# A change to a kernel

A Trainium2 kernel in raw Bass. Each change is traced through the code before it is run; then its result is given, and at the end why.

## The inputs

From the reference program:

~~~python
kernel_name = 'mk_prb_d1_jaxref_r4_92c536'
~~~

The reference program's inputs, by name, type and shape:

~~~text
L0_attn_x: float32 [4, 1024, 256]
L0_attn_W_qkv: float32 [256, 768]
L0_attn_b_qkv: float32 [768]
L0_attn_W_out: float32 [256, 256]
L0_attn_b_out: float32 [256]
L0_ffn_w_gate: float32 [16, 256]
L0_ffn_w1_e: float32 [16, 128, 256]
L0_ffn_w3_e: float32 [16, 128, 256]
L0_ffn_w2_e: float32 [16, 256, 128]
L0_ffn_w1_s: float32 [256, 256]
L0_ffn_w3_s: float32 [256, 256]
L0_ffn_w2_s: float32 [256, 256]
~~~

## The kernel

This version passes the check below. Parts that the changes do not touch are left out, as marked.

~~~python
from contextlib import ExitStack
import numpy as np
import concourse.bass as bass
from concourse import mybir
F32 = mybir.dt.float32
BF16 = mybir.dt.bfloat16
F32R = mybir.dt.float32r
I32, U32 = mybir.dt.int32, mybir.dt.uint32
ALU = mybir.AluOpType
ACT = mybir.ActivationFunctionType
AX = mybir.AxisListType
P = 128
B, T, C = 4, 1024, 256
N = B * T
H, D = 16, 16
NT = N // P
TPB = T // P
CC = C // P
E, F = 16, 128
NS = 2
G, TOPG, TOPK = 4, 2, 4
NX = N * TOPK // P + E
# ... lines 23 to 25 left out
HG = 4
NG = B * H // HG
GR = HG * D
QH = T // 2
VW = D + 1
# ... lines 31 to 34 left out
KR = TERMS * D
MR = PARTS
LANE = 64
SCALE = D ** -0.5
def need(eng, sem, n):
    if isinstance(n, int) and n <= 0:
        return
    eng.wait_ge(sem, n)
# ... lines 43 to 46 left out
    def __init__(self, eng, sem, passed=None):
        self.eng, self.sem, self.passed, self.base, self.n = eng, sem, passed, 0, 0
    def link(self, ins):
        self.n += 1
        ins.then_inc(self.sem, 1)
        self.follow(self.passed)
# ... lines 53 to 65 left out
def steps(eng, n, per, total, work):
    deepest = max(lag for lag, _ in work)
    def round_(j, count=per):
        for s in range(count):
            for lag, part in work:
                k = j * per + s - lag
                if isinstance(k, int) and not 0 <= k < total:
                    continue
                part(k, (s - lag) % per, j + (s - lag) // per)
    round_(0)
# ... lines 76 to 82 stand in the diff
        ps = lambda n, s: ctx.enter_context(nc.psum_tensor(n, s, F32))
        sem = lambda n: ctx.enter_context(nc.semaphore(n))
# ... lines 85 to 90 stand in the diff
        brest = sb("brest", [1, W])
        bparts = [sb(f"bpart{n}", [1, W], BF16) for n in range(3)]
# ... lines 93 to 95 left out
        ident = keep["ident"]
# ... lines 97 to 99 left out
        std = sb("std", [P, NT])
# ... lines 101 to 107 stand in the diff
        qr = sb("qr", [P, 2, 2 * C])
# ... lines 109 to 115 left out
        pT = [ps(f"pT{i}", [P, 512]) for i in range(2)]
        pQ = [ps(f"pQ{i}", [P, 512]) for i in range(2)]
        pV = [ps(f"pV{i}", [P, 512]) for i in range(2)]
        pR = [ps(f"pR{i}", [P, 512]) for i in range(2)]
        x_in = [sem(f"x_in{b}") for b in range(B)]
# ... lines 121 to 123 left out
        dve_own, pool_own = sem("dve_own_a"), sem("pool_own_a")
        var_ok, std_ok, root_ok = sem("var_ok"), sem("std_ok"), sem("root_ok")
        xn_ok, xT_ok, xt_ok = sem("xn_ok"), sem("xT_ok"), sem("xt_ok")
        qk_ok, qks_ok, vg_ok, vs_ok = sem("qk_ok"), sem("qks_ok"), sem("vg_ok"), sem("vs_ok")
        rc_ok, rs_ok, qr_ok, qrT_ok = sem("rc_ok"), sem("rs_ok"), sem("qr_ok"), sem("qrT_ok")
# ... lines 129 to 134 stand in the diff
        block = ctx.enter_context(nc.Block())
        x_tiles = x.rearrange("b (n p) c -> b p n c", p=P)
        TURN, PROJ, ROT, BACK = 2, 3, 4, 6
        @block.sync
        def _(sp):
# ... lines 140 to 145 left out
            sp.dma_start(ropesb[:], rope.rearrange("(n p) a d -> p n a d", p=P)).then_inc(c_in, 16)
            for b in range(1, B):
                sp.dma_start(xs[:, b * TPB:(b + 1) * TPB, :], x_tiles[b]).then_inc(x_in[b], 16)
# ... lines 149 to 154 stand in the diff
            def first_loads(k, t, b):
# ... lines 156 to 161 left out
            def store_parts(k, t, b):
                if t % 4 == 3 and k < NT - TPB:
                    sp.wait_ge(p1_ok, k + 1)
# ... lines 165 to 171 stand in the diff
        def _(pool):
# ... lines 173 to 283 left out
        def _(act):
# ... lines 285 to 296 left out
            def normalise(k, t, b):
                if t == 0:
                    act.wait_ge(root_ok, 1 if isinstance(k, int) and k == 0 else 2)
                need(act, xT_ok, k - 3)
                need(act, xn_out[t % 4], (b * TPB // 4 + t // 4) * 16)
                pick = lambda a: a.rearrange("p a b -> p (a b)")
                nc.scalar.activation(xn[:, t % 4, :], pick(xs[:, bass.ds(k, 1), :]), ACT.Identity,
# ... lines 304 to 311 stand in the diff
                need(act, qr_ok, k - 1)
                nc.scalar.activation(qks[:, t % 2, :], pQ[t % 2][:, :], ACT.Copy).then_inc(qks_ok, 1)
                act.wait_ge(vg_ok, k + 1)
# ... lines 315 to 335 left out
        def _(pe):
# ... lines 337 to 340 left out
            def turn(k, t, b):
                pe.wait_ge(xn_ok, k + 1)
                need(pe, xt_ok, k - 1)
                for c in range(CC):
                    mm = pe.transpose(pT[t % 2][:, c * P:(c + 1) * P], xn[:, t % 4, c * P:(c + 1) * P], ident[:])
                mm.then_inc(xT_ok, 1)
            def project(k, t, b):
                pe.wait_ge(xt_ok, k + 1)
# ... lines 349 to 361 stand in the diff
                pe.wait_ge(qr_ok, k + 1)
# ... lines 363 to 369 left out
    for part in range(PARTS):
# ... lines 371 to 386 left out
    rows = bass.ds(b * TPB, TPB)
# ... lines 388 to 445 left out
        own.link(v.tensor_reduce(keep["wk"][:, rows, :], gb["mw"][:], AX.X, ALU.add))
def running_count(v, own, gb, name):
    for sh, src, dst in ((1, name, "c"), (2, "c", "ex2"), (4, "ex2", "c"), (8, "c", "ms")):
        to = gb[dst][:] if dst == "ms" else gb[dst][:, :, PAD:]
        own.link(v.tensor_tensor(to, gb[src][:, :, PAD:], gb[src][:, :, PAD - sh:PAD - sh + E], ALU.add))
QUADS = 16
# ... lines 452 to 454 left out
SWITCH = (32 - AHEAD) // 2
ROWS1, ROWS0 = SWITCH, SWITCH + 8
# ... lines 457 to 460 left out
    half, pair, qi, par = task // 16, task % 16 // 8, task % 8 // 2, task % 2
    return half, par, pair, qi
def column(task):
    half, par, pair, qi = place_of(task)
# ... lines 465 to 483 left out
        dst = plan["s0" if n % 2 == 0 else "s1"]
# ... lines 485 to 499 left out
    for sh, src, dst in ((1, "nt", "c0"), (2, "c0", "c1"), (4, "c1", "c0"), (8, "c0", "c1")):
# ... lines 501 to 510 left out
    for sh, src, dst in ((1, "pad", "d0"), (2, "d0", "d1"), (4, "d1", "d0"), (8, "d0", "d1")):
# ... lines 512 to 547 left out
    for src, dst, runs, done in ((s_k, kt, K_RUNS, done), (s_q[0], qt[:, 0, :, :], Q_RUNS, done),
                                 (s_q[1], qt[:, 1, :, :], Q_RUNS, late)):
# ... lines 550 to 562 left out
def stage_b(nc, s_q, s_k, s_v, s_o, s_xn, s_xg, w13, w2, w_out, b_out, keep, first):
    with ExitStack() as ctx:
        sb = lambda n, s, d=F32: ctx.enter_context(nc.sbuf_tensor(n, s, d))
        sem = lambda n: ctx.enter_context(nc.semaphore(n))
        qt = [first["qt"], sb("qt1", [P, 2, HG // 2, QH], F32R)]
        kt = first["kt"]
        vt = [first["vt"], sb("vt1", [P, KC, HG * VW])]
        pr = sb("pr", [P, 8, QH])
# ... lines 571 to 579 stand in the diff
        po = ctx.enter_context(nc.psum_tensor("po", [P, 512], F32))
        qk_in = [first["qk_in"], sem("qk_in1")]
        late_in = [first["late_in"], sem("late_in1")]
        v_in = [first["v_in"], sem("v_in1")]
        pre_ok, keep_ok, tot_ok = sem("pre_ok"), sem("keep_ok"), sem("tot_ok")
        st_ok, exp_ok, pv_ok = sem("st_ok"), sem("exp_ok"), sem("pv_ok")
# ... lines 586 to 592 stand in the diff
            ("s0", [P, NT, E], F32), ("s1", [P, NT, E], F32), ("itile", [P, 2], I32), ("ijt", [P, E], I32), ("jt", [P, E], F32), ("pad", [P, E], F32),
# ... lines 594 to 604 left out
        row_in = [sem(f"row_in{i}") for i in range(2)]
# ... lines 606 to 612 stand in the diff
        before = [sum(len(uses(i)) for i in range(k)) for k in range(QUADS + 1)]
        PER = before[QUADS]
        def place(g, k, i):
            return FIRST + g * PER + before[k] + i
        @block.sync
        def _(sp):
            def load(buf, gi):
                load_operands(sp, s_q, s_k, qt[buf], kt[buf], gi, qk_in[buf], late_in[buf])
            def load_v(buf, j, gg):
                load_values(sp, s_v, vt[buf], j, gg, v_in[buf])
            def rows(use, half, buf):
                sp.wait_ge(mx_free, use + 1)
                for par in range(2):
# ... lines 626 to 636 stand in the diff
            rows(FIRST_ROWS, 0, 0)
            store_half(sp, s_q, s_k, first["stg"], B - 1, 1, first["st_out"][1])
            for i in range(2):
# ... lines 640 to 645 stand in the diff
                    if not (isinstance(g, int) and g == 0):
                        sp.wait_ge(st_ok, g * 64)
                        load(1 - gg, (g + 1) % NG)
# ... lines 649 to 661 stand in the diff
                if g == 0:
                    for i in range(2):
                        sp.wait_ge(first["st_out"][i], STORES * 16 * B)
# ... lines 665 to 674 left out
            rounds(sp, NG // 2, body)
            for i in range(2):
# ... lines 677 to 683 stand in the diff
        def _(pool):
            own = Chain(pool, pool_own, passed)
# ... lines 686 to 701 left out
                nc.gpsimd.tensor_copy(plan["slot"][:, sl, :], keep["where"][:, bass.ds(n * TOPK, TOPK)])\
                    .then_inc(slot_ok, 1)
                nc.gpsimd.tensor_copy(plan["rows"][:, sl, :, C:RW], plan["tok"][:, bass.ds(n, 1), :].rearrange("p a k -> p k a"))\
                    .then_inc(slot_ok, 1)
                wait_alone(pool, row_in[sl], 16 * (uses + 1), passed)
                nc.gpsimd.tensor_copy(plan["rows"][:, sl, 1:TOPK, 0:C],
                                      plan["rows"][:, sl, 0:1, 0:C].to_broadcast([P, TOPK - 1, C])).then_inc(slot_ok, 1)
# ... lines 709 to 719 left out
                    planned.link(nc.gpsimd.tensor_copy(plan["rows"][:, :, :, C], ids))
# ... lines 721 to 757 left out
        def _(act):
            def body(j):
                for gg in range(2):
                    g = j * 2 + gg
                    for k in range(QUADS):
                        q = g * QUADS + k
                        need(act, pv_ok, 2 * (q - 1))
                        for i in range(4):
                            act.wait_ge(st_ok, q * 4 + i + 1)
                            nc.scalar.activation(pr[:, (k % 2) * 4 + ORDER[i], :], pst[bank(gg, k, i)][:, :], ACT.Exp,
                                                 scale=SCALE).then_inc(exp_ok, 1)
# ... lines 769 to 785 stand in the diff
                half, col = task // 16, column(task)
                dve.wait_ge(mx_full, use + 1)
                nc.vector.tensor_reduce(mx[:, half, col:col + 1], pm[slot][:, :, :].rearrange("p a n -> p (a n)"),
                                        AX.X, ALU.max).then_inc(mx_free, 1)
            def maxrows(use, slot, half, sent):
# ... lines 791 to 804 stand in the diff
                if use == FIRST_ROWS - 3:
# ... lines 806 to 811 left out
            def body(j):
                for gg in range(2):
                    g = j * 2 + gg
                    for k in range(QUADS):
# ... lines 816 to 819 left out
# ... lines 820 to 840 stand in the diff
# ... lines 841 to 851 left out
            def turn_rows(slot, use, half, n):
                need(pe, mx_free, use - 1)
# ... lines 854 to 865 stand in the diff
                par, pair = h // 2, h % 2
                rows = slice(par * LANE, par * LANE + KR + MR)
# ... lines 868 to 893 left out
            def body(j):
                for gg in range(2):
                    g = j * 2 + gg
                    for k in range(QUADS):
# ... lines 898 to 905 left out
                        for m in range(2):
# ... lines 907 to 911 left out
                            if k == 1 and m == 0:
                                pe.wait_ge(v_in[gg], 16 * (j + 1))
                            if not (isinstance(q, int) and q == 0):
# ... lines 915 to 947 stand in the diff
        sem = lambda n: ctx.enter_context(nc.semaphore(n))
        w13, w2, eid = keep["w13"], keep["w2"], keep["eid"]
        slot, xg, ys = keep["slot"], keep["xg"], keep["ys"]
        xt = sb("xt_c", [P, 2, CC, P])
# ... lines 952 to 957 stand in the diff
        slot_ok = sem("c_slot_ok")
        g_in, y_out, o_out = keep["g_in"], keep["y_out"], keep["o_out"]
        xT_ok, xt_ok, gu_ok, sg_ok, hb_ok, hT_ok, ht_ok, yy_ok, ys_ok = (
            sem("c_" + n) for n in ("xT_ok", "xt_ok", "gu_ok", "sg_ok", "hb_ok", "hT_ok", "ht_ok", "yy_ok", "ys_ok"))
# ... lines 962 to 980 stand in the diff
                wait_alone(pool, g_in[t], 16 * (j + 1), passed)
                if not isinstance(j, int):
                    wait_alone(pool, y_out[t % 4], 16 * (2 * j + t // 4 - 1), passed)
                nc.gpsimd.tensor_copy(slot[:, t:t + 1], xg[:, t, C:RW]).then_inc(slot_ok, 1)
            def store(k, t, j):
                wait_alone(pool, slot_ok, k + 1, passed)
                wait_alone(pool, ys_ok, k + 1, passed)
                pool.indirect_dma_start(
                    out=s_y, out_offset=bass.IndirectOffsetOnAxis(ap=slot[:, t:t + 1], axis=0),
                    in_=ys[:, t % 4, :], in_offset=None).then_inc(y_out[t % 4], 16)
# ... lines 991 to 993 left out
            def turned(k, t, j):
                act.wait_ge(xT_ok, k + 1)
                need(act, gu_ok, k - 1)
                nc.scalar.activation(xt[:, t % 2, :, :], pT[t % 2][:, 0:C].rearrange("p (c n) -> p c n", c=CC),
                                     ACT.Copy).then_inc(xt_ok, 1)
            def silu(k, t, j):
                act.wait_ge(gu_ok, k + 1)
                need(act, hb_ok, k - 1)
                nc.scalar.activation(sg[:, t % 2, :], pG[t % 2][:, 0:F], ACT.Silu).then_inc(sg_ok, 1)
            steps(act, NX // PER, PER, NX, [(0, turned), (UP, silu)])
        @block.vector
        def _(dve):
            def output(k, t, j):
                dve.wait_ge(yy_ok, k + 1)
                need(dve, y_out[t % 4], (2 * j + t // 4) * 16)
                nc.vector.tensor_copy(ys[:, t % 4, :], pY[t % 2][:, 0:C]).then_inc(ys_ok, 1)
            def turned(k, t, j):
                dve.wait_ge(hT_ok, k + 1)
                need(dve, yy_ok, k - 1)
                nc.vector.tensor_copy(ht[:, t % 2, :], pH[t % 2][:, 0:P]).then_inc(ht_ok, 1)
            def gated(k, t, j):
                dve.wait_ge(sg_ok, k + 1)
# ... lines 1016 to 1022 stand in the diff
# ... lines 1023 to 1029 left out
            def turn(k, t, j):
                pe.wait_ge(g_in[t], 16 * (j + 1))
                need(pe, xt_ok, k - 1)
                for c in range(CC):
                    mm = pe.transpose(pT[t % 2][:, c * P:(c + 1) * P], xg[:, t, c * P:(c + 1) * P], ident[:])
                mm.then_inc(xT_ok, 1)
            def up(k, t, j):
                pe.wait_ge(xt_ok, k + 1)
                need(pe, hb_ok, k - 1)
                for c in range(CC):
                    mm = pe.matmul(pG[t % 2][:, 0:2 * F], xt[:, t % 2, c, :],
                                   w13[:, c, chosen(t), :].rearrange("p a n -> p (a n)"),
                                   start=(c == 0), stop=(c == CC - 1))
                mm.then_inc(gu_ok, 1)
            def turn_h(k, t, j):
                pe.wait_ge(hb_ok, k + 1)
                need(pe, ht_ok, k - 1)
                pe.transpose(pH[t % 2][:, 0:P], hb[:, t % 2, :], ident[:]).then_inc(hT_ok, 1)
            def down(k, t, j):
                pe.wait_ge(ht_ok, k + 1)
                need(pe, ys_ok, k - 1)
                pe.matmul(pY[t % 2][:, 0:C], ht[:, t % 2, :],
# ... lines 1052 to 1192 stand in the diff
        sb = lambda n, shape, d=F32: ctx.enter_context(nc.sbuf_tensor(n, shape, d))
        keep = dict(
            sel=sb("sel", [P, NT, E], BF16),
            mk=sb("mk", [P, NT, TOPK, E]),
            wk=sb("wk", [P, NT, TOPK]),
            pre=sb("pre", [P, NT, E]),
            tiles=sb("tiles", [P, NT, E]), tot=sb("tot", [P, E]),
            ones=sb("ones", [P, P], BF16), below=sb("below", [P, P], BF16),
# ... lines 1201 to 1207 stand in the diff
            vt=sb("vt0", [P, KC, HG * VW]),
# ... lines 1209 to 1227 stand in the diff
    cos, sin = np.cos(angle), np.sin(angle)
# ... lines 1229 to 1234 left out
    up = lambda e, s: np.concatenate([np.asarray(e), np.asarray(s).reshape(NS, F, C)], 0).transpose(2, 0, 1)
# ... lines 1236 to 1252 left out
~~~

## The check

Each version is built for the chip and then run in the instruction-level simulator with its race detector on. The run must end, and the outputs must be finite and agree with the reference within bounds. A version can fail by a data race, a semaphore race, a deadlock, NaN or inf, wrong values, a read of memory that it has not written, or a refusal by the build. The simulator fills memory that was never written with NaN and refuses most reads of bytes that still belong to an earlier tile.

## Change 1, to the kernel above

~~~diff
--- before.py
+++ after.py
@@ -76,7 +76,14 @@
     with eng.Fori(1, n) as j:
         round_(j)
     round_(n, deepest)
-def stage_a(nc, x, w_qkvg, b_qkv, rope, s_q, s_k, s_v, s_xn, keep, first):
+def straight(total, per, work):
+    deepest = max(lag for lag, _ in work)
+    for n in range(total + deepest):
+        for lag, part in work:
+            k = n - lag
+            if 0 <= k < total:
+                part(k, k % per, k // per)
+def stage_a(nc, x, w_qkvg, b_qkv, rope, s_q, s_k, s_v, s_xn, s_xt, keep, first):
     W = 3 * C + E
     with ExitStack() as ctx:
         sb = lambda n, s, d=F32: ctx.enter_context(nc.sbuf_tensor(n, s, d))
@@ -85,6 +92,7 @@
         stg = sb("stg", [P, 2, PARTS, 4, 4 * P], F32R)
         vst = sb("vst", [P, 2, H, VW])
         xn = sb("xn_a", [P, 4, C])
+        xt = sb("xt_a", [P, 4, CC, P])
         xs = sb("xs", [P, NT, C])
         wsb = sb("wsb", [P, CC, W])
         brow = sb("brow", [1, W])
@@ -101,7 +109,6 @@
         rstd = sb("rstd", [P, NT])
         nwt = sb("nwt", [P, NT])
         shift = sb("shift", [P, NT])
-        xt = sb("xt_a", [P, 2, CC, P])
         qks = sb("qks", [P, 2, 2 * C])
         rc = sb("rc", [P, 2, 2 * C])
         rs = sb("rs", [P, 2, 2 * C])
@@ -129,6 +136,7 @@
         p1_ok, p2_ok = sem("p1_ok"), sem("p2_ok")
         first["stg"] = stg
         st_out, v_out, xn_out = first["st_out"], first["v_out"], first["xn_out"]
+        xt_out = first["xt_out"]
         lg_ok, ex_ok, ex_used = sem("lg_ok"), sem("ex_ok"), sem("ex_used")
         sel_ok, mats_ok = sem("sel_ok"), sem("mats_ok")
         passed, passed_dve = sem("passed_a"), sem("passed_dve_a")
@@ -149,6 +157,10 @@
             def store_xn(k, t, b):
                 sp.wait_ge(xn_ok, k + 1)
                 sp.dma_start(s_xn[bass.ds(k * P, P), :], xn[:, t % 4, :]).then_inc(xn_out[t % 4], 16)
+            def store_xt(k, t, b):
+                sp.wait_ge(xt_ok, k + 1)
+                sp.dma_start(s_xt.rearrange("(c p) n -> p c n", p=P)[:, :, k * P:(k + 1) * P], xt[:, t % 4, :, :])\
+                    .then_inc(xt_out[t % 4], 16)
             def store_v(k, t, b):
                 sp.wait_ge(vs_ok, k + 1)
                 sp.dma_start(s_v[bass.ds(k * P, P), :, :], vst[:, t % 2, :, :]).then_inc(v_out[t % 2], 16)
@@ -165,7 +177,7 @@
                     sp.wait_ge(p2_ok, k + 1)
                     store_half(sp, s_q, s_k, stg, b, t // 4, st_out[t // 4])
             for k in range(NT + BACK):
-                for lag, part in ((0, store_xn), (PROJ, store_v), (0, first_loads), (BACK, store_parts)):
+                for lag, part in ((0, store_xn), (TURN, store_xt), (PROJ, store_v), (0, first_loads), (BACK, store_parts)):
                     if 0 <= k - lag < NT:
                         part(k - lag, (k - lag) % TPB, (k - lag) // TPB)
         @block.gpsimd
@@ -304,8 +316,9 @@
                                      bias=shift[:, bass.ds(k, 1)], scale=rstd[:, bass.ds(k, 1)]).then_inc(xn_ok, 1)
             def turn(k, t, b):
                 act.wait_ge(xT_ok, k + 1)
-                need(act, vg_ok, k - 1)
-                nc.scalar.activation(xt[:, t % 2, :, :], pT[t % 2][:, 0:C].rearrange("p (c n) -> p c n", c=CC),
+                need(act, vg_ok, k - 3)
+                need(act, xt_out[t % 4], (b * TPB // 4 + t // 4) * 16)
+                nc.scalar.activation(xt[:, t % 4, :, :], pT[t % 2][:, 0:C].rearrange("p (c n) -> p c n", c=CC),
                                      ACT.Copy).then_inc(xt_ok, 1)
             def take(k, t, b):
                 act.wait_ge(qk_ok, k + 1)
@@ -349,13 +362,13 @@
                 need(pe, qks_ok, k - 1)
                 pe.matmul(pQ[t % 2][:, :], ones3[:], bias3[:, 0:2 * C], start=True, stop=False)
                 for c in range(CC):
-                    mm = pe.matmul(pQ[t % 2][:, :], xt[:, t % 2, c, :], wsb[:, c, 0:2 * C],
+                    mm = pe.matmul(pQ[t % 2][:, :], xt[:, t % 4, c, :], wsb[:, c, 0:2 * C],
                                    start=False, stop=(c == CC - 1))
                 mm.then_inc(qk_ok, 1)
                 need(pe, lg_ok, k - 1)
                 pe.matmul(pV[t % 2][:, 0:C + E], ones3[:], bias3[:, 2 * C:W], start=True, stop=False)
                 for c in range(CC):
-                    mm = pe.matmul(pV[t % 2][:, 0:C + E], xt[:, t % 2, c, :], wsb[:, c, 2 * C:W],
+                    mm = pe.matmul(pV[t % 2][:, 0:C + E], xt[:, t % 4, c, :], wsb[:, c, 2 * C:W],
                                    start=False, stop=(c == CC - 1))
                 mm.then_inc(vg_ok, 1)
             def back(k, t, b):
@@ -571,9 +584,7 @@
         mx = sb("mx", [P, 2, 16])
         mp = sb("mp", [P, 2, 2, PARTS, 8], F32R)
         mrow = sb("mrow", [16 * PARTS, 2, P], F32R)
-        osb = sb("osb", [P, QH])
-        rec = sb("rec", [P, 16])
-        on, o_out = keep["on"], keep["o_out"]
+        osb, o_out = keep["osb"], keep["o_out"]
         ident = keep["ident"]
         pm = [ctx.enter_context(nc.psum_tensor(f"pm{i}", [P, 2, 512], F32)) for i in range(2)]
         pst = [ctx.enter_context(nc.psum_tensor(f"pst{i}", [P, 512], F32)) for i in range(3)]
@@ -586,7 +597,7 @@
         mx_full, mx_free = sem("mx_full"), sem("mx_free")
         mp_ok = sem("mp_ok")
         mrow_in = [sem(f"mrow_in{i}") for i in range(2)]
-        osb_ok, rec_ok = sem("osb_ok"), sem("rec_ok")
+        osb_ok = sem("osb_ok")
         pool_own, passed = sem("pool_own_b"), sem("passed_b")
         plan = {n: sb("p_" + n, sh, d) for n, sh, d in (
              ("itok", [P, NT * TOPK], I32), ("tok", [P, NT, TOPK], F32),
@@ -606,7 +617,7 @@
         block = ctx.enter_context(nc.Block())
         def uses(k):
             tasks = [(AHEAD + 2 * k + i) % 32 for i in range(2)]
-            more = {2: ["out"], 10: ["out"], ROWS1: ["rows"], ROWS0: ["rows"]}.get(k, [])
+            more = {ROWS1: ["rows"], ROWS0: ["rows"]}.get(k, [])
             return tasks + more
         FIRST = AHEAD + 1
         FIRST_ROWS = 18
@@ -626,11 +637,12 @@
                     at, n = par * LANE + KR, 8 * PARTS
                     sp.dma_start(qt[buf][at:at + MR, half, :, :].bitcast(F32),
                                  mrow[par * n:(par + 1) * n, half, :].bitcast(F32)).then_inc(mrow_in[half], 16)
-            def store(use, half, j, gg):
-                sp.wait_ge(mx_free, use + 1)
-                dst = s_o[bass.ds((j // 2) * T + half * QH, QH), bass.ds((j % 2) * 2 * GR + gg * GR, GR)]
-                sp.dma_start(dst.rearrange("(n p) c -> p n c", p=P),
-                             on[:, half, :, :, :].rearrange("p n h d -> p n (h d)")).then_inc(o_out[half], 16)
+            def store(u, half, j, gg):
+                sp.wait_ge(osb_ok, u + 1)
+                dst = s_o[bass.ds((j % 2) * 2 * HG + gg * HG, HG), :, bass.ds((j // 2) * T + half * QH, QH)]
+                for h in range(HG):
+                    sp.dma_start(dst[h:h + 1].rearrange("a w t -> (a w) t"), osb[32 * h:32 * h + VW, half, :])\
+                        .then_inc(o_out[half], 16)
             load(1, 1)
             load_v(1, 0, 1)
             store_half(sp, s_q, s_k, first["stg"], B - 1, 0, first["st_out"][0])
@@ -640,6 +652,7 @@
                 sp.wait_ge(first["v_out"][i], 16 * NT // 2)
             for i in range(4):
                 sp.wait_ge(first["xn_out"][i], 16 * NT // 4)
+                sp.wait_ge(first["xt_out"][i], 16 * NT // 4)
             def body(j):
                 for gg in range(2):
                     g = j * 2 + gg
@@ -649,13 +662,13 @@
                         sp.wait_ge(pv_ok, 2 * g * QUADS)
                         load_v(1 - gg, (j + gg) % (NG // 2), 1 - gg)
                     if gg == 1:
-                        store(place(g, 2, 2), 1, j, 0)
+                        store(2 * g - 1, 1, j, 0)
                     elif not (isinstance(j, int) and j == 0):
-                        store(place(g, 2, 2), 1, j - 1, 1)
+                        store(2 * g - 1, 1, j - 1, 1)
                     rows(place(g, ROWS1, 2), 1, gg)
                     if isinstance(g, int):
                         weights(g)
-                    store(place(g, 10, 2), 0, j, gg)
+                    store(2 * g, 0, j, gg)
                     rows(place(g, ROWS0, 2), 0, 1 - gg)
             def weights(g):
                 w_in = keep["w_in"]
@@ -677,7 +690,7 @@
                 sp.wait_ge(plan_out[i], 64 * NT // 2)
             for k in range(FIRST_XG):
                 load_slots(sp, s_xg, keep, k, k)
-            store(FIRST + NG * PER, 1, NG // 2 - 1, 1)
+            store(2 * NG - 1, 1, NG // 2 - 1, 1)
             sp.wait_ge(mrow_in[0], 32 * (NG + 1))
             sp.wait_ge(eid_in, 32)
         @block.gpsimd
@@ -769,17 +782,18 @@
                             if k % 8 == 0 and i == 3:
                                 u = 2 * g + k // 8 - 1
                                 if not (isinstance(u, int) and u < 0):
-                                    take_o(u)
-            def take_o(u):
+                                    take_o(u, 0 if k else 1, g if k else g - 1)
+            def take_o(u, half, outs):
                 act.wait_ge(pv_ok, 16 * (u + 1))
-                nc.scalar.activation(osb[:, :], po[:, :], ACT.Copy).then_inc(osb_ok, 1)
+                need(act, o_out[half], outs * 16 * HG)
+                nc.scalar.activation(osb[:, half, :], po[:, :], ACT.Copy).then_inc(osb_ok, 1)
             act.wait_ge(pre_ok, 1)
             nc.scalar.activation(keep["tiles"][:].rearrange("p n e -> p (n e)"), pst[2][:, :], ACT.Copy)\
                 .then_inc(keep_ok, 1)
             nc.scalar.activation(keep["pre"][:].rearrange("p n e -> p (n e)"), po[:, :], ACT.Copy)\
                 .then_inc(keep_ok, 1)
             rounds(act, NG // 2, body)
-            take_o(2 * NG - 1)
+            take_o(2 * NG - 1, 1, NG - 1)
         @block.vector
         def _(dve):
             def maximum(use, slot, task):
@@ -791,14 +805,6 @@
                 dve.wait_ge(mx_full, use + 1)
                 need(dve, mrow_in[half], 32 * sent)
                 nc.vector.tensor_copy(mrow[:, half, :], pm[slot][0:16 * PARTS, 0, 0:P]).then_inc(mx_free, 1)
-            def normalise(use, slot, half, u, outs):
-                dve.wait_ge(mx_full, use + 1)
-                o = pm[slot][:, 0, :].rearrange("p (m w) -> p m w", w=32)
-                nc.vector.reciprocal(rec[:].unsqueeze(2), o[:, :, D:VW]).then_inc(rec_ok, 1)
-                dve.wait_ge(rec_ok, u + 1)
-                need(dve, o_out[half], outs * 16)
-                nc.vector.tensor_tensor(on[:, half, :, :, :].rearrange("p n h d -> p (n h) d"), o[:, :, 0:D],
-                                        rec[:].unsqueeze(2).to_broadcast([P, 16, D]), ALU.mult).then_inc(mx_free, 1)
             planned = Chain(dve, plan_dve)
             for use in range(FIRST):
                 n = use - (use > FIRST_ROWS)
@@ -820,21 +826,12 @@
                         for i, what in enumerate(uses(k)):
                             use = place(g, k, i)
                             slot = (FIRST + before[k] + i) % 2
-                            if what == "out":
-                                u = 2 * g + k // 8 - 1
-                                half = (k // 8 + 1) % 2
-                                if isinstance(u, int) and u < 0:
-                                    dve.wait_ge(mx_full, use + 1)
-                                    nc.vector.memset(rec[:], 1.0).then_inc(mx_free, 1)
-                                    continue
-                                normalise(use, slot, half, u, g - (1 if half else 0))
-                            elif what == "rows":
+                            if what == "rows":
                                 half = 1 if k == ROWS1 else 0
                                 maxrows(use, slot, half, g if half else g + 1)
                             else:
                                 maximum(use, slot, what)
             rounds(dve, NG // 2, body)
-            normalise(FIRST + NG * PER, (FIRST + NG * PER) % 2, 1, 2 * NG - 1, NG - 1)
         @block.tensor
         def _(pe):
             def scores_max(buf, task, slot, use):
@@ -854,12 +851,6 @@
                 pe.wait_ge(mp_ok, n + 1)
                 pe.matmul(pm[slot][0:16 * PARTS, 0, 0:P], mp[:, half, :, :, :].rearrange("p u a c -> p (u a c)").bitcast(F32),
                           ident[:], start=True, stop=True).then_inc(mx_full, 1)
-            def turn_out(slot, use, u):
-                need(pe, mx_free, use - 1)
-                pe.wait_ge(osb_ok, u + 1)
-                for n in range(4):
-                    mm = pe.transpose(pm[slot][:, 0, n * P:(n + 1) * P], osb[:, n * P:(n + 1) * P], ident[:])
-                mm.then_inc(mx_full, 1)
             def scores(buf, k, i, q):
                 half, kc, h, s = k // 8, k % 8, ORDER[i], 4 * q + i
                 need(pe, exp_ok, s - 1 if buf == 0 and k == 0 and i < 2 else s - 2)
@@ -915,33 +906,20 @@
                                 pb, pk = (gg, k - 1) if k else (1 - gg, QUADS - 1)
                                 pv(pb, pk, q - 1, 2 * g + pk // 8 if k else 2 * g - 1, m)
                         if len(us) == 3:
-                            if us[2] == "out":
-                                u = 2 * g + k // 8 - 1
-                                if isinstance(u, int) and u < 0:
-                                    need(pe, mx_free, place(g, k, 2) - 1)
-                                    pe.transpose(pm[slots[2]][:, 0, 0:P], ident[:], ident[:]).then_inc(mx_full, 1)
-                                else:
-                                    turn_out(slots[2], place(g, k, 2), u)
-                            else:
-                                turn_rows(slots[2], place(g, k, 2), 1 if k == ROWS1 else 0,
-                                          2 * g + (1 if k == ROWS1 else 2))
+                            turn_rows(slots[2], place(g, k, 2), 1 if k == ROWS1 else 0,
+                                      2 * g + (1 if k == ROWS1 else 2))
             for j in range(NG // 2):
                 body(j)
             for part in range(2):
                 pv(1, QUADS - 1, NG * QUADS - 1, 2 * NG - 1, part)
-            end = FIRST + NG * PER
-            turn_out(end % 2, end, 2 * NG - 1)
-BUF_D, EARLY = 8, 4
+BUF_X, BUF_Y = 8, 4
 FIRST_XG = 8
 def load_slots(eng, s_xg, keep, k, t):
     eng.dma_start(keep["xg"][:, t, :], s_xg[bass.ds(k * P, P), :]).then_inc(keep["g_in"][t], 16)
-def load_token_tile(eng, x, s_xn, s_o, keep, k, buf):
-    rows = bass.ds(k * P, P)
-    done = keep["in_ok"][buf]
-    eng.dma_start(keep["xr"][:, buf, :], x.rearrange("b t c -> (b t) c")[rows, :]).then_inc(done, 16)
-    eng.dma_start(keep["xo"][:, buf, 0, :], s_xn[rows, :]).then_inc(done, 16)
-    eng.dma_start(keep["xo"][:, buf, 1, :], s_o[rows, :]).then_inc(done, 16)
-def stage_c(nc, x, s_xn, s_o, s_xg, s_y, keep):
+def load_token_tile(eng, x, keep, k):
+    eng.dma_start(keep["xr"][:, k % BUF_X, :], x.rearrange("b t c -> (b t) c")[k * P:(k + 1) * P, :])\
+        .then_inc(keep["x_in"][k % BUF_X], 16)
+def stage_c(nc, x, s_xt, s_o, s_rec, s_xg, s_y, keep):
     PER, HALF = 8, 4
     with ExitStack() as ctx:
         sb = lambda n, s, d=F32: ctx.enter_context(nc.sbuf_tensor(n, s, d))
@@ -952,6 +930,12 @@
         sg = sb("sg_c", [P, 2, F])
         hb = sb("hb_c", [P, 2, F])
         ht = sb("ht_c", [P, 2, P])
+        sums = sb("sums", [P, QH])
+        recs = sb("recs", [P, QH])
+        rb = sb("rb", [P, 2, QH])
+        sums_in, recs_ok, recs_out = sem("sums_in"), sem("recs_ok"), sem("recs_out")
+        rb_in, on_ok, ot_in = [sem(f"rb_in{i}") for i in range(2)], sem("on_ok"), sem("ot_in")
+        ot, xT = keep["ot"], keep["xT"]
         ident = keep["ident"]
         pT, pG, pH, pY = ([ctx.enter_context(nc.psum_tensor(f"c_{n}{i}", [P, 512], F32)) for i in range(2)]
                           for n in ("pT", "pG", "pH", "pY"))
@@ -962,19 +946,42 @@
         passed = sem("passed_c")
         block = ctx.enter_context(nc.Block())
         UP, HT, DOWN = 1, 3, 4
+        NORM, PIECES = 36, 16
         @block.sync
         def _(sp):
             for i in range(2):
-                sp.wait_ge(o_out[i], 16 * NG)
-            for k in range(EARLY):
-                load_token_tile(sp, x, s_xn, s_o, keep, k, k)
+                sp.wait_ge(o_out[i], 16 * HG * NG)
+            sp.dma_start(sums[:], s_o[:, D, :].rearrange("h (b t) -> h b t", t=QH)).then_inc(sums_in, 16)
+            def load_rows(n):
+                c, b = n // B, n % B
+                sp.dma_start(ot[:, c, b * T:(b + 1) * T],
+                             s_o[c * H // 2:(c + 1) * H // 2, 0:D, b * T:(b + 1) * T]).then_inc(ot_in, 16)
+            def load_recs(n):
+                c, m = n % CC, n // CC
+                if n == 0:
+                    sp.wait_ge(recs_ok, 1)
+                    sp.dma_start(s_rec.rearrange("h (b t) -> (h b) t", t=QH), recs[:]).then_inc(recs_out, 16)
+                    sp.wait_ge(recs_out, 16)
+                need(sp, on_ok, n - 1)
+                rows = s_rec[c * H // 2:(c + 1) * H // 2, m * QH:(m + 1) * QH].unsqueeze(1)
+                sp.dma_start(rb[:, n % 2, :], rows.to_broadcast([H // 2, D, QH])).then_inc(rb_in[n % 2], 16)
             def load(k, t, j):
-                if isinstance(k, int) and k < FIRST_XG:
+                if k >= PER and (k - PER) % 3 == 0 and (k - PER) // 3 < 2 * B:
+                    load_rows((k - PER) // 3)
+                if k >= NORM and (k - NORM) % 6 == 0 and (k - NORM) // 6 < PIECES:
+                    load_recs((k - NORM) // 6)
+                if k >= NORM and (k - NORM) % 16 == 3 and (k - NORM) // 16 < B:
+                    b = (k - NORM) // 16
+                    sp.dma_start(xT[b], s_xt.rearrange("(c p) n -> p c n", p=P)[:, :, b * T:(b + 1) * T])\
+                        .then_inc(keep["xT_in"], 16)
+                if k >= NX - BUF_X:
+                    load_token_tile(sp, x, keep, k - NX + BUF_X)
+                if k < FIRST_XG:
                     return
                 need(sp, xT_ok, k - PER + 1)
                 need(sp, slot_ok, k - PER + 1)
                 load_slots(sp, s_xg, keep, k, t)
-            steps(sp, NX // PER, PER, NX, [(0, load)])
+            straight(NX, PER, [(0, load)])
         @block.gpsimd
         def _(pool):
             def place(k, t, j):
@@ -1016,7 +1023,19 @@
                 need(dve, hT_ok, k - 1)
                 nc.vector.tensor_tensor(hb[:, t % 2, :], pG[t % 2][:, F:2 * F], sg[:, t % 2, :], ALU.mult)\
                     .then_inc(hb_ok, 1)
-            steps(dve, NX // PER, PER, NX, [(DOWN, output), (HT, turned), (UP, gated)])
+            def normalise(k, t, j):
+                if k == 4:
+                    dve.wait_ge(sums_in, 16)
+                    nc.vector.reciprocal(recs[:], sums[:]).then_inc(recs_ok, 1)
+                n, late = divmod(k - NORM - 4, 6)
+                if late or not 0 <= n < PIECES:
+                    return
+                c, m = n % CC, n // CC
+                cols = slice(m * QH, (m + 1) * QH)
+                dve.wait_ge(ot_in, 16 * 2 * B)
+                dve.wait_ge(rb_in[n % 2], 16 * (n // 2 + 1))
+                nc.vector.tensor_tensor(ot[:, c, cols], ot[:, c, cols], rb[:, n % 2, :], ALU.mult).then_inc(on_ok, 1)
+            straight(NX, PER, [(DOWN, output), (HT, turned), (UP, gated), (0, normalise)])
         @block.tensor
         def _(pe):
             pe.wait_ge(keep["w_in"], 64)
@@ -1052,141 +1071,117 @@
                           w2[:, chosen(t), :].rearrange("p a n -> p (a n)"),
                           start=True, stop=True).then_inc(yy_ok, 1)
             steps(pe, NX // PER, PER, NX, [(0, look_up), (0, turn), (DOWN, down), (HT, turn_h), (UP, up)])
-def stage_d(nc, x, s_xn, s_o, s_y, out, keep):
-    PER, HALF, BUF = 8, 4, BUF_D
-    used = lambda t, j, n: j * PER // n + t // n
+def stage_d(nc, x, s_y, out, keep):
     with ExitStack() as ctx:
         sb = lambda n, s, d=F32: ctx.enter_context(nc.sbuf_tensor(n, s, d))
         sem = lambda n: ctx.enter_context(nc.semaphore(n))
         w13, w2, wo, bo = keep["w13"], keep["w2"], keep["w_out"], keep["b_out"]
-        xr, xo, in_ok = keep["xr"], keep["xo"], keep["in_ok"]
-        xot = sb("xot", [P, BUF, 4, P])
-        yg = sb("yg", [P, BUF, TOPK, C])
-        acc = sb("acc", [P, 2, C])
-        sg = sb("sg_d", [P, 2, NS, F])
-        hb = sb("hb_d", [P, 2, NS, F])
-        ht = sb("ht_d", [P, 2, NS, P])
-        ys = sb("ys_d", [P, 2, C])
-        ident = keep["ident"]
-        pT, pG, pH, pA = ([ctx.enter_context(nc.psum_tensor(f"d_{n}{i}", [P, 512], F32)) for i in range(2)]
-                          for n in ("pT", "pG", "pH", "pA"))
-        yg_in = [sem(f"yg_in{i}") for i in range(BUF)]
-        y_out = [sem(f"yd_out{i}") for i in range(2)]
-        xT_ok, xt_ok, gu_ok, sg_ok, hb_ok, hT_ok, ht_ok, pa_ok, acc_ok, ys_ok = (
-            sem("d_" + n) for n in ("xT_ok", "xt_ok", "gu_ok", "sg_ok", "hb_ok", "hT_ok", "ht_ok",
-                                    "pa_ok", "acc_ok", "ys_ok"))
-        dve_own, passed = sem("dve_own_d"), sem("passed_d")
+        xT, ot, xr, x_in = keep["xT"], keep["ot"], keep["xr"], keep["x_in"]
+        yg = sb("yg", [P, BUF_Y, TOPK, C])
+        acc = sb("acc", [P, 4, C])
+        sg = sb("sg_d", [P, 2, QH])
+        hT = sb("hT_d", [P, 2, NS, QH])
+        ys = sb("ys_d", [P, 4, C])
+        pG, pA = ([ctx.enter_context(nc.psum_tensor(f"d_{n}{i}", [P, 512], F32)) for i in range(4)]
+                  for n in ("pG", "pA"))
+        yg_in = [sem(f"yg_in{i}") for i in range(BUF_Y)]
+        y_out = [sem(f"yd_out{i}") for i in range(4)]
+        gate_ok, up_ok, sg_ok, h_ok, pa_ok, acc_ok, ys_ok = (
+            sem("d_" + n) for n in ("gate_ok", "up_ok", "sg_ok", "h_ok", "pa_ok", "acc_ok", "ys_ok"))
+        dve_own = sem("dve_own_d")
         block = ctx.enter_context(nc.Block())
         od = out.rearrange("b t c -> (b t) c")
-        UP, HT, SUM, DOWN = 1, 3, 3, 4
+        PER, SUM, DOWN = 4, 2, 4
         @block.sync
         def _(sp):
-            def load(k, t, j):
-                if isinstance(k, int) and k < EARLY:
-                    return
-                need(sp, xT_ok, k - BUF + 1)
-                need(sp, acc_ok, k - BUF + 1)
-                load_token_tile(sp, x, s_xn, s_o, keep, k, t % BUF)
-            def load_y(k, t, j):
-                if isinstance(k, int) and k == 0:
-                    for i in range(4):
-                        sp.wait_ge(keep["y_out"][i], 16 * NX // 4)
-                need(sp, acc_ok, k - BUF + 1)
-                rows = s_y[bass.ds(k * P * TOPK, P * TOPK), :].rearrange("(p r) c -> p r c", r=TOPK)
-                sp.dma_start(yg[:, t % BUF, :, :], rows).then_inc(yg_in[t % BUF], 16)
-            def store(k, t, j):
+            for i in range(4):
+                sp.wait_ge(keep["y_out"][i], 16 * NX // 4)
+            def load(k, t, g):
+                need(sp, acc_ok, k - BUF_Y + 1)
+                rows = s_y[k * P * TOPK:(k + 1) * P * TOPK, :].rearrange("(p r) c -> p r c", r=TOPK)
+                sp.dma_start(yg[:, k % BUF_Y, :, :], rows).then_inc(yg_in[k % BUF_Y], 16)
+                if k >= BUF_X:
+                    need(sp, acc_ok, k - BUF_X + 1)
+                    load_token_tile(sp, x, keep, k)
+            def store(k, t, g):
                 sp.wait_ge(ys_ok, k + 1)
-                sp.dma_start(od[bass.ds(k * P, P), :], ys[:, t % 2, :]).then_inc(y_out[t % 2], 16)
-            steps(sp, NT // PER, PER, NT, [(0, load), (0, load_y), (DOWN + 1, store)])
-            for i in range(2):
-                sp.wait_ge(y_out[i], 16 * NT // 2)
+                sp.dma_start(od[k * P:(k + 1) * P, :], ys[:, k % 4, :]).then_inc(y_out[k % 4], 16)
+            straight(NT, PER, [(0, load), (DOWN + 1, store)])
+            for i in range(4):
+                sp.wait_ge(y_out[i], 16 * NT // 4)
         @block.scalar
         def _(act):
-            def turned(k, t, j):
-                act.wait_ge(xT_ok, k + 1)
-                need(act, pa_ok, k - BUF + 1)
-                nc.scalar.activation(xot[:, t % BUF, :, :], pT[t % 2][:, :].rearrange("p (k n) -> p k n", k=4), ACT.Copy)\
-                    .then_inc(xt_ok, 1)
-            def silu(k, t, j):
-                act.wait_ge(gu_ok, k + 1)
-                need(act, hb_ok, k - 1)
-                nc.scalar.activation(sg[:, t % 2, :, :],
-                                     pG[t % 2][:, :].rearrange("p (s g f) -> p s g f", s=NS, g=2)[:, :, 0, :], ACT.Silu)\
-                    .then_inc(sg_ok, 1)
-            steps(act, NT // PER, PER, NT, [(0, turned), (UP, silu)])
+            def silu(k, t, g):
+                if t % 2:
+                    return
+                u = k // 2
+                act.wait_ge(gate_ok, u + 1)
+                need(act, h_ok, u - 1)
+                nc.scalar.activation(sg[:, u % 2, :], pG[u % 2 * 2][:, :], ACT.Silu).then_inc(sg_ok, 1)
+            straight(NT, PER, [(0, silu)])
         @block.vector
         def _(dve):
             own = Chain(dve, dve_own)
             v = nc.vector
-            def output(k, t, j):
+            def gated(k, t, g):
+                if t % 2:
+                    return
+                u = k // 2
+                dve.wait_ge(up_ok, u + 1)
+                dve.wait_ge(sg_ok, u + 1)
+                need(dve, pa_ok, 4 * (g - 1))
+                v.tensor_tensor(hT[:, g % 2, u % 2, :], pG[u % 2 * 2 + 1][:, :], sg[:, u % 2, :], ALU.mult)\
+                    .then_inc(h_ok, 1)
+            def output(k, t, g):
                 dve.wait_ge(pa_ok, k + 1)
                 dve.wait_ge(acc_ok, k + 1)
-                need(dve, y_out[t % 2], used(t, j, 2) * 16)
-                v.tensor_tensor(ys[:, t % 2, :], pA[t % 2][:, 0:C], acc[:, t % 2, :], ALU.add).then_inc(ys_ok, 1)
-            def turned(k, t, j):
-                dve.wait_ge(hT_ok, k + 1)
-                need(dve, pa_ok, k - 1)
-                v.tensor_copy(ht[:, t % 2, :, :], pH[t % 2][:, 0:NS * P].rearrange("p (s n) -> p s n", s=NS))\
-                    .then_inc(ht_ok, 1)
-            def gated(k, t, j):
-                dve.wait_ge(sg_ok, k + 1)
-                need(dve, hT_ok, k - 1)
-                v.tensor_tensor(hb[:, t % 2, :, :],
-                                pG[t % 2][:, :].rearrange("p (s g f) -> p s g f", s=NS, g=2)[:, :, 1, :],
-                                sg[:, t % 2, :, :], ALU.mult).then_inc(hb_ok, 1)
-            def combine(k, t, j):
-                own.base, own.n = k * TOPK, 0
-                dve.wait_ge(in_ok[t % BUF], 48 * (used(t, j, BUF) + 1))
-                need(dve, ys_ok, k - 1)
-                own.link(v.tensor_tensor(acc[:, t % 2, :], xr[:, t % BUF, :], bo[:], ALU.add))
-                dve.wait_ge(yg_in[t % BUF], 16 * (used(t, j, BUF) + 1))
+                need(dve, y_out[k % 4], k // 4 * 16)
+                v.tensor_tensor(ys[:, k % 4, :], pA[k % 4][:, 0:C], acc[:, k % 4, :], ALU.add).then_inc(ys_ok, 1)
+            def combine(k, t, g):
+                dve.wait_ge(x_in[k % BUF_X], 16 * (k // BUF_X + 1))
+                need(dve, ys_ok, k - 3)
+                own.link(v.tensor_tensor(acc[:, k % 4, :], xr[:, k % BUF_X, :], bo[:], ALU.add))
+                dve.wait_ge(yg_in[k % BUF_Y], 16 * (k // BUF_Y + 1))
                 for n in range(TOPK):
-                    w = keep["wk"][:, bass.ds(k, 1), n:n + 1].rearrange("p a b -> p (a b)")
-                    ins = v.scalar_tensor_tensor(out=acc[:, t % 2, :], in0=yg[:, t % BUF, n, :], scalar=w,
-                                                 in1=acc[:, t % 2, :], op0=ALU.mult, op1=ALU.add)
+                    ins = v.scalar_tensor_tensor(out=acc[:, k % 4, :], in0=yg[:, k % BUF_Y, n, :],
+                                                 scalar=keep["wk"][:, k, n:n + 1], in1=acc[:, k % 4, :],
+                                                 op0=ALU.mult, op1=ALU.add)
                     if n < TOPK - 1:
                         own.link(ins)
                 ins.then_inc(acc_ok, 1)
-            steps(dve, NT // PER, PER, NT, [(DOWN, output), (HT, turned), (UP, gated), (SUM, combine)])
+            straight(NT, PER, [(0, gated), (DOWN, output), (SUM, combine)])
         @block.tensor
         def _(pe):
-            def turn(k, t, j):
-                pe.wait_ge(in_ok[t % BUF], 48 * (used(t, j, BUF) + 1))
-                need(pe, xt_ok, k - 1)
-                for n in range(4):
-                    mm = pe.transpose(pT[t % 2][:, n * P:(n + 1) * P],
-                                      xo[:, t % BUF, n // 2, (n % 2) * P:(n % 2 + 1) * P], ident[:])
-                mm.then_inc(xT_ok, 1)
-            def up(k, t, j):
-                pe.wait_ge(xt_ok, k + 1)
-                need(pe, hb_ok, k - 1)
+            def up(k, t, g):
+                if t % 2:
+                    return
+                u, b = k // 2, k // TPB
+                if k % TPB == 0:
+                    pe.wait_ge(keep["xT_in"], 16 * B)
+                need(pe, h_ok, u - 1)
+                for gu, done in enumerate((gate_ok, up_ok)):
+                    for c in range(CC):
+                        mm = pe.matmul(pG[u % 2 * 2 + gu][:, :], w13[:, c, E + u % 2, gu * F:(gu + 1) * F],
+                                       xT[b][:, c, g % 2 * QH:(g % 2 + 1) * QH], start=(c == 0), stop=(c == CC - 1))
+                    mm.then_inc(done, 1)
+            def down(k, t, g):
+                pe.wait_ge(h_ok, 2 * g + 2)
+                need(pe, ys_ok, k - 3)
                 for c in range(CC):
-                    mm = pe.matmul(pG[t % 2][:, :], xot[:, t % BUF, c, :],
-                                   w13[:, c, E:E + NS, :].rearrange("p s n -> p (s n)"),
-                                   start=(c == 0), stop=(c == CC - 1))
-                mm.then_inc(gu_ok, 1)
-            def turn_h(k, t, j):
-                pe.wait_ge(hb_ok, k + 1)
-                need(pe, ht_ok, k - 1)
+                    pe.matmul(pA[k % 4][:, 0:C], ot[:, c, k * P:(k + 1) * P], wo[:, c, :], start=(c == 0), stop=False)
                 for n in range(NS):
-                    mm = pe.transpose(pH[t % 2][:, n * P:(n + 1) * P], hb[:, t % 2, n, :], ident[:])
-                mm.then_inc(hT_ok, 1)
-            def down(k, t, j):
-                pe.wait_ge(ht_ok, k + 1)
-                need(pe, ys_ok, k - 1)
-                for c in range(CC):
-                    pe.matmul(pA[t % 2][:, 0:C], xot[:, t % BUF, 2 + c, :], wo[:, c, :], start=(c == 0), stop=False)
-                for n in range(NS):
-                    mm = pe.matmul(pA[t % 2][:, 0:C], ht[:, t % 2, n, :], w2[:, E + n, :], start=False,
-                                   stop=(n == NS - 1))
+                    mm = pe.matmul(pA[k % 4][:, 0:C], hT[:, g % 2, n, t * P:(t + 1) * P], w2[:, E + n, :],
+                                   start=False, stop=(n == NS - 1))
                 mm.then_inc(pa_ok, 1)
-            steps(pe, NT // PER, PER, NT, [(0, turn), (DOWN, down), (HT, turn_h), (UP, up)])
+            straight(NT, PER, [(0, up), (DOWN, down)])
 def program(nc, x, w_qkvg, b_qkv, rope, w13, w2, w_out, b_out, out):
     s_q = nc.dram_tensor("s_q", [2, B, PARTS, D, H, QH], F32).ap()
     s_k = nc.dram_tensor("s_k", [B, PARTS, D, H, T], F32).ap()
     s_v = nc.dram_tensor("s_v", [N, H, VW], F32).ap()
     s_xn = nc.dram_tensor("s_xn", [N, C], F32).ap()
-    s_o = nc.dram_tensor("s_o", [N, C], F32).ap()
+    s_xt = nc.dram_tensor("s_xt", [C, N], F32).ap()
+    s_o = nc.dram_tensor("s_o", [H, VW, N], F32).ap()
+    s_rec = nc.dram_tensor("s_rec", [H, N], F32).ap()
     s_xg = nc.dram_tensor("s_xg", [NX * P, RW], F32).ap()
     s_y = nc.dram_tensor("s_y", [N * TOPK + E * P, C], F32).ap()
     with ExitStack() as ctx:
@@ -1201,7 +1196,8 @@
             where=sb("where", [P, NT * TOPK], U32),
             eid=sb("eid", [1, 2 * P], I32),
             ident=sb("ident", [P, P]),
-            in_ok=[ctx.enter_context(nc.semaphore(f"in_ok{i}")) for i in range(BUF_D)],
+            xT_in=ctx.enter_context(nc.semaphore("xT_in")),
+            x_in=[ctx.enter_context(nc.semaphore(f"xr_in{i}")) for i in range(BUF_X)],
             w_in=ctx.enter_context(nc.semaphore("w_in_c")))
         first = dict(
             qt=sb("qt0", [P, 2, HG // 2, QH], F32R), kt=[sb(f"kt{i}", [P, HG // 2, T], F32R) for i in range(2)],
@@ -1209,19 +1205,22 @@
             qk_in=ctx.enter_context(nc.semaphore("qk_in0")),
             st_out=[ctx.enter_context(nc.semaphore(f"st_out{i}")) for i in range(2)],
             v_out=[ctx.enter_context(nc.semaphore(f"v_out{i}")) for i in range(2)],
+            xt_out=[ctx.enter_context(nc.semaphore(f"xt_out{i}")) for i in range(4)],
             xn_out=[ctx.enter_context(nc.semaphore(f"xn_out{i}")) for i in range(4)],
             late_in=ctx.enter_context(nc.semaphore("late_in0")), v_in=ctx.enter_context(nc.semaphore("v_in0")))
-        stage_a(nc, x, w_qkvg, b_qkv, rope, s_q, s_k, s_v, s_xn, keep, first)
+        stage_a(nc, x, w_qkvg, b_qkv, rope, s_q, s_k, s_v, s_xn, s_xt, keep, first)
         keep.update(w13=sb("w13s", [P, CC, E + NS, 2 * F]), w2=sb("w2s", [P, E + NS, C]),
-                    w_out=sb("wos", [P, CC, C]), b_out=sb("bos", [P, C]), on=sb("on", [P, 2, 4, HG, D]),
+                    w_out=sb("wos", [P, CC, C]), b_out=sb("bos", [P, C]), osb=sb("osb", [P, 2, QH]),
                     xg=sb("xg", [P, FIRST_XG, RW]), slot=sb("slot_c", [P, FIRST_XG], U32), ys=sb("ys_c", [P, 4, C]),
                     g_in=[ctx.enter_context(nc.semaphore(f"g_in{i}")) for i in range(FIRST_XG)],
                     o_out=[ctx.enter_context(nc.semaphore(f"o_out{i}")) for i in range(2)],
                     y_out=[ctx.enter_context(nc.semaphore(f"yc_out{i}")) for i in range(4)])
         stage_b(nc, s_q, s_k, s_v, s_o, s_xn, s_xg, w13, w2, w_out, b_out, keep, first)
-        keep.update(xr=sb("xr", [P, BUF_D, C]), xo=sb("xo", [P, BUF_D, 2, C]))
-        stage_c(nc, x, s_xn, s_o, s_xg, s_y, keep)
-        stage_d(nc, x, s_xn, s_o, s_y, out, keep)
+        keep.update(xr=sb("xr", [P, BUF_X, C]), ot=sb("ot", [P, CC, N]))
+        free = [t[:].bitcast(F32) for t in first["kt"]] + [first["qt"][:].rearrange("p a b t -> p a (b t)").bitcast(F32)]
+        keep.update(xT=free + [sb("xT3", [P, CC, T])[:]])
+        stage_c(nc, x, s_xt, s_o, s_rec, s_xg, s_y, keep)
+        stage_d(nc, x, s_y, out, keep)
 def rope_table():
     inv = (1.0 / ROPE_BASE ** (np.arange(0, D, 2, dtype=np.float32) / np.float32(D))).astype(np.float32)
     angle = (np.arange(T, dtype=np.float32)[:, None] * inv[None, :]).astype(np.float64)
~~~

### Trace

1. The hunks, in order.
- `straight` is added: a fully unrolled walk with integer k.
- Stage A: `xt` goes from 2 to 4 slots and `store_xt` writes the new DRAM `s_xt` with `xt_out[4]`. Act's `turn` now waits on `vg_ok` at k-3 and on `xt_out`.
- Stage B: `rec`, `on`, `normalise` and `turn_out` go. `osb` is `[P, 2, QH]` in `keep`. `uses` loses "out". `store` sends four `[17,512]` DMAs per half to `s_o[H, VW, N]`.
- Stage C: `sums`, `recs`, `rb`, `ot`, `xT` and `s_rec` are new; sync and vector use `straight`.
- Stage D: rewritten with transposed `xT`/`ot`, 4+4 PSUM banks and four-slot rings.
- `program`: `xT` overlays `kt0`, `kt1` and `qt0`, plus `xT3`.

2. Stage A, slot reuse. Does dropping `vg_ok` from k-1 to k-3 expose `xt`? Slot k%4 was last read by project(k-4), whose `vg_ok` makes the count k-3. The store of k-4 is awaited through `(b * TPB // 4 + t // 4) * 16`: k=4 gives 16, k=12 gives 48, k=31 gives 112. The slot's earlier stores number 1, 3 and 7, so these are exact. `pT` keeps its guard, `need(pe, xt_ok, k - 1)`.

3. Stage A, sync order. Iteration n runs store_xn(n), then store_xt(n-2), then store_v(n-3). Turn(k) needs the store of k-4, issued at iteration k-2, which first waits for xn of k-2. That normalise comes before turn(k). No cycle is seen; act's lag list is left out. The end waits of `16 * NT // 4` = 128 match 8 stores per slot.

4. Stage B, numbering. PER becomes 32+2=34, still even, so the slot parity `(FIRST + before[k] + i) % 2` holds in every g. PE, vector and sync all take numbers from `place`. A third use is now always "rows", which both the PE and vector branches assume. The last use is FIRST+16*34-1, and the former end use is gone on PE, vector and sync alike.

5. Did `turn_out` carry PE's only wait on `osb_ok` before `po` is overwritten? The old calls stood at k=2 and 10, while `pv(pb, pk, ...)` for the new half already starts at k=1 and 9, receiving u as an argument. So the removed wait came too late to have been that guard; pv's own wait lies in the left-out lines.

6. `osb` reuse. With k=0, take_o(2g-1) on half 1 needs (g-1)*64: g=1 gives none and g=2 gives 64, the one earlier half-1 store of four DMAs. With k=8, take_o(2g) needs g*64. The last call, take_o(31,1,15), needs 960 = 15*64. Each count is a full total, since the next store waits for `osb_ok`. Stage C waits for `16 * HG * NG` = 1024 = 16 stores of 64. Sync at group g stores u=2g-1, rows, then 2g, in act's own order.

7. Layout. The old view `(m w)` with w=32 put head h at 32h and its sum at column D. The new store sends partitions 32h..32h+16 to rows 0..16 of `s_o`, so row 16 is the sum. Heads `(j % 2) * 2 * HG + gg * HG` match the old columns divided by D.

8. Stage C shapes. `ot[:, c, ...]` is [128,1024] against a source [8,16,1024]; could the builder refuse? The passing code already moves `mrow` [8*PARTS,128] into `qt` [MR,2,512], equal in elements and unequal in shape, so such a DMA is accepted. Order h,d gives partition 16h'+d, which is channel c*128+p for `wo`. `sums` holds (h,b) on partition 8h+b, and `recs` returns through "(h b) t". The broadcast repeats h over d on the source side, which a DMA may do.

9. Stage C timing. load_rows runs at k=8..29, eight times, and vector waits for 128. load_recs n runs at k=36+6n, to 126; normalise n at 40+6n, to 130, below NX=144. Sync's `need(sp, on_ok, n - 1)` frees `rb[n%2]` after normalise n-2, at vector iteration 28+6n, which needs nothing from sync beyond 36+6n. `rb_in` is 16*(n//2+1): n=0 gives 16, n=15 gives 128. `recs_ok` comes at k=4, before sync's k=36. The DRAM round trip closes with `sp.wait_ge(recs_out, 16)`; the Trainium skill's DMA page asks for exactly such a completion wait. xT loads fall at 39, 55, 71 and 87, x loads at 136..143.

10. Overlay. At g=15 `load(0, 0)` prefetches into `kt0`/`qt0`; can it be in flight when xT[0] or xT[2] lands? The wrapped score tasks at the end of g=15 read this buffer. FIRST_ROWS=18 inside `range(FIRST)` means AHEAD is at least 18, so the wrap reaches tasks 16 and 17, half 1, which need the late load too. Row DMAs into `qt0` are closed by `sp.wait_ge(mrow_in[0], 32 * (NG + 1))`. PE's waits on `qk_in`/`late_in` are left out. The last prefetch into `vt0` is not overlaid.

11. Stage D, PE and act. u=k//2, bank pair u%2. `need(pe, h_ok, u - 1)` means gated(u-2) is done, and it had waited for `sg_ok`, so both readers are finished. Weights `[128,128]` by xT `[128,512]` fill one bank. down(k) waits `h_ok` 2g+2: k=0 needs 2, reached at vector iteration 2, before PE's iteration 4; k=31 needs 16. `pA[k%4]` waits `ys_ok` k-3. hT parity g%2 waits `pa_ok` 4(g-1), all of group g-2.

12. Stage D, vector and sync. combine(k) links four times, so `own` advancing without a base reset still equals the former k*TOPK start. `acc` waits `ys_ok` k-3, `yg` waits `acc_ok` k-3, and `xr` waits `acc_ok` k-7. Output(k) waits y_out k//4*16; store(k-4) is issued at sync iteration k+1, whose load needs combine(k-3), vector iteration k-1, before output at k+4. No cycle appears. Final waits of 128 match 8 stores per slot. `xT_in` at 64 is the full count of four loads.

13. Space in D, in bytes per partition: keep 16448, first 26752, second update 74816 (RW=257), third 49152, locals 36864; total 204032 against about 212992. It fits by 8 KiB. Stage B changes by -64 bytes. Stage A grows 2 KiB and its full total cannot be formed. PSUM in D is exactly eight banks.

14. Engine rules. `tensor_tensor` in gated has one PSUM input; `ot` and `rb` both start at partition 0; fp32 operands are used throughout. The xT views are bitcasts to F32, and DMA fills them as F32.

15. Weighing. No fault was found on the printed lines. The riskiest new access is the xT load over `kt0`/`qt0`, closed by the wrapped score tasks that consume the prefetch and by the `mrow_in[0]` wait; what remains is the unseen waits and stage A's space. The forecast is that the version passes.

Verdict before the run: it passes the check (chance of passing: 82 in 100).

### Result

The version passed the check. It also gave the right result on a Trainium2 chip.

## Why change 1 passed

A near version deadlocked:

~~~text
DeadlockException: Deadlock detected!
simulate(): machine quiescent with 5 timeline(s) still parked — deadlock:
  Core 0: PL waits for DVE, DVE waits for SP, SP waits for PL.
  The program has branches, so an instruction said to be still to come may never run.
  Core 0: PL is stuck at I-11461 (EventSemaphore, just before kernel.py:995): c_ys_ok (Sem226) is 27 and must be >= 28. DVE I-11879 (TensorCopy, kernel.py:1016) would add 1, but comes 3 instructions after I-11875, where DVE is stuck; 116 more instructions would add to it.
[cut]
~~~

From that version to this one:

~~~diff
--- before.py
+++ after.py
@@ -947,5 +947,5 @@
         block = ctx.enter_context(nc.Block())
         UP, HT, DOWN = 1, 3, 4
-        NORM, PIECES = 26, 16
+        NORM, PIECES = 36, 16
         @block.sync
         def _(sp):
@@ -967,10 +967,10 @@
                 sp.dma_start(rb[:, n % 2, :], rows.to_broadcast([H // 2, D, QH])).then_inc(rb_in[n % 2], 16)
             def load(k, t, j):
-                if k % 7 == 4 and k // 7 < 2 * B:
-                    load_rows(k // 7)
-                if k >= NORM and (k - NORM) % 7 == 0 and (k - NORM) // 7 < PIECES:
-                    load_recs((k - NORM) // 7)
-                if k % 7 == 6 and k // 7 < B:
-                    b = k // 7
+                if k >= PER and (k - PER) % 3 == 0 and (k - PER) // 3 < 2 * B:
+                    load_rows((k - PER) // 3)
+                if k >= NORM and (k - NORM) % 6 == 0 and (k - NORM) // 6 < PIECES:
+                    load_recs((k - NORM) // 6)
+                if k >= NORM and (k - NORM) % 16 == 3 and (k - NORM) // 16 < B:
+                    b = (k - NORM) // 16
                     sp.dma_start(xT[b], s_xt.rearrange("(c p) n -> p c n", p=P)[:, :, b * T:(b + 1) * T])\
                         .then_inc(keep["xT_in"], 16)
@@ -1028,5 +1028,5 @@
                     dve.wait_ge(sums_in, 16)
                     nc.vector.reciprocal(recs[:], sums[:]).then_inc(recs_ok, 1)
-                n, late = divmod(k - NORM - 4, 7)
+                n, late = divmod(k - NORM - 4, 6)
                 if late or not 0 <= n < PIECES:
                     return
~~~

The easiest place to break was vector's `normalise` in stage C. Before its first multiply it waits `dve.wait_ge(ot_in, 16 * 2 * B)`, 128, for all eight `load_rows`. Vector runs in order, so every later `output` stands behind that wait. Sync can issue a row load only after its earlier `need(sp, slot_ok, k - PER + 1)` waits are met, and those are fed by Pool, which also waits for `ys_ok`.

Here the row loads stand at k=8, 11, ..., 29 and the first `normalise` at k=40. Sync needs `slot_ok` of only 21 (from k=28) to reach the last of them.

The near version placed them at k=4, 11, ..., 53, while the first `normalise` came at 26+4=30. By then vector had done `output` 0 to 26, so `c_ys_ok` was 27, as the message says, and Pool wanted 28. Sync, to reach k=53, needed `slot_ok` 45 from its k=52 load, from a Pool parked on store 27. That is the printed cycle PL, DVE, SP. The message does not name vector's or sync's semaphore; `ot_in` and `slot_ok` are likely. The `load_recs` lead over `normalise` is four iterations in both versions, so it is not the difference. The deciding rule, in-order waits whose producer must come early enough, comes from code and message. The version also passed on the chip.

The trace in hindsight. Step 9 decided it: it gives row loads at 8 to 29, the wait for 128 and normalise from 40. It does not compare 29 with 40 or carry the chain through Pool's `ys_ok` wait, and step 15 names the xT overlay as the riskiest access instead. The recount agrees on 1024 for `o_out`, 960 for the last `take_o`, `rb_in` 16 to 128, and 204032 bytes. Steps 3, 5 and 10 rested on left-out lines (act's lag list, pv's wait, PE's operand waits), and step 13 took RW=257 unprinted and could not total stage A. The result settles those for this build, and the chip result adds that the outputs were right there.

To carry over. When one-off loads and a bulk wait are interleaved into a software pipeline, compare the producer's iteration of the last load with the consumer's iteration of the first wait, and follow which other engines must advance for the producer to get there.
